# A change to a kernel

A Trainium2 kernel in raw Bass for eight cores. Each change is traced through the code before it is run; then its result is given, and at the end why.

## The inputs

From the reference program:

~~~python
kernel_name = 'mk_recurrent_d1_jaxref_2048_9c1908'
def setup_inputs(seed: int = 0):
    np.random.seed(seed)
    _w = jnp.asarray
    def _L0_attn_setup():
        import jax, jax.numpy as jnp
        import numpy as np
        B, T, FEATS, HEAD = (2, 2048, 2048, 16)
        DIM_HEAD = FEATS // HEAD
        EPS = float(jnp.finfo(jnp.float32).eps)
        def _rms_norm(u, g):
            return u * jax.lax.rsqrt(jnp.mean(u * u, axis=-1, keepdims=True) + EPS) * g
        key = jax.random.key(seed)
        kx, kw = jax.random.split(key)
        x = jax.random.normal(kx, (B, T, FEATS), dtype=jnp.float32)
        W = jax.random.normal(kw, (FEATS, FEATS), dtype=jnp.float32) / np.sqrt(FEATS)
        g1 = jnp.ones((DIM_HEAD,), dtype=jnp.float32)
        g2 = jnp.ones((DIM_HEAD,), dtype=jnp.float32)
        g3 = jnp.ones((DIM_HEAD,), dtype=jnp.float32)
        return {'x': x, 'W': W, 'g1': g1, 'g2': g2, 'g3': g3}
    _L0_attn_in = _L0_attn_setup()
    def _L0_ffn_setup():
        import jax, jax.numpy as jnp
        import numpy as np
        HIDDEN = 2048
        INTER = 8192
        B, S = (4, 1024)
        def _qmatmul(x, w_int8, scale):
            y = jnp.einsum('bsh,ho->bso', x, w_int8.astype(x.dtype))
            return y * scale
        key = jax.random.key(seed)
        ks = jax.random.split(key, 7)
        x = jax.random.normal(ks[0], (B, S, HIDDEN), dtype=jnp.float32)
        w_gate = jax.random.randint(ks[1], (HIDDEN, INTER), -128, 128, dtype=jnp.int32).astype(jnp.int8)
        w_up = jax.random.randint(ks[2], (HIDDEN, INTER), -128, 128, dtype=jnp.int32).astype(jnp.int8)
        w_down = jax.random.randint(ks[3], (INTER, HIDDEN), -128, 128, dtype=jnp.int32).astype(jnp.int8)
        s_gate = jax.random.uniform(ks[4], (INTER,), dtype=jnp.float32) * 0.02 + 0.001
        s_up = jax.random.uniform(ks[5], (INTER,), dtype=jnp.float32) * 0.02 + 0.001
        s_down = jax.random.uniform(ks[6], (HIDDEN,), dtype=jnp.float32) * 0.02 + 0.001
        return {'x': x, 'w_gate': w_gate, 'w_up': w_up, 'w_down': w_down, 's_gate': s_gate, 's_up': s_up, 's_down': s_down}
    _L0_ffn_in = _L0_ffn_setup()
    _d = {
        "L0_attn_x": _L0_attn_in["x"],
        "L0_attn_W": _L0_attn_in["W"],
        "L0_attn_g1": _L0_attn_in["g1"],
        "L0_attn_g2": _L0_attn_in["g2"],
        "L0_attn_g3": _L0_attn_in["g3"],
        "L0_ffn_w_gate": _L0_ffn_in["w_gate"],
        "L0_ffn_w_up": _L0_ffn_in["w_up"],
        "L0_ffn_w_down": _L0_ffn_in["w_down"],
        "L0_ffn_s_gate": _L0_ffn_in["s_gate"],
        "L0_ffn_s_up": _L0_ffn_in["s_up"],
        "L0_ffn_s_down": _L0_ffn_in["s_down"],
    }
    _x0 = _d["L0_attn_x"]
    _d["L0_attn_x"] = jax.random.normal(jax.random.fold_in(jax.random.key(seed), 1), (4, 2048, 2048), dtype=_x0.dtype)
    del _x0
    return _d
~~~

## The kernel

This version passes the check below. Parts that the changes do not touch are left out, as marked.

~~~python
import numpy as np
import ml_dtypes
import concourse.bass as bass
import concourse.mybir as mybir
from concourse.bass_utils import run_bass_kernel_spmd
from contextlib import ExitStack
F32 = mybir.dt.float32
BF16 = mybir.dt.bfloat16
I8 = mybir.dt.int8
AF = mybir.ActivationFunctionType
AX = mybir.AxisListType
ALU = mybir.AluOpType
KB = 1024
NTB = 16
NH = 16
NT = 2048
NC = 2048
ITOT = 8192
SEMAPHORES = (
    "ident_in", "small_in", "consts_set", "gq_set",
    "x_in0", "x_in1", "x_in2",
    "ln_part", "ln_mean", "ln_set", "ln_rstd", "xn_set", "xn_turned", "xnT_set",
# ... lines 23 to 25 left out
    "cs_done", "cs_copied", "s_all", "rs_set", "f_out", "f_in", "z_set", "y_done", "y_set",
    "early_gate", "early_up", "early_clamped", "early_exp", "early_inv", "early_gated", "early_fused",
# ... lines 28 to 31 left out
def build():
    nc = bass.Bass("TRN2", target_bir_lowering=False)
    x_in = nc.dram_tensor("x_in", [NT, NC], F32, kind="ExternalInput")
    wt_in = nc.dram_tensor("wt_in", [NC, NC], F32, kind="ExternalInput")
    ws_in = nc.dram_tensor("ws_in", [NC, NC], F32, kind="ExternalInput")
    g1_in = nc.dram_tensor("g1_in", [128, 1], F32, kind="ExternalInput")
    g2_in = nc.dram_tensor("g2_in", [128, 1], F32, kind="ExternalInput")
    g3_in = nc.dram_tensor("g3_in", [128, 1], F32, kind="ExternalInput")
    wgu_in = nc.dram_tensor("wgu_in", [64, 128, 2, 16, 128], I8, kind="ExternalInput")
    wd_in = nc.dram_tensor("wd_in", [64, 128, 4, 512], I8, kind="ExternalInput")
    sg_in = nc.dram_tensor("sg_in", [128, 64], F32, kind="ExternalInput")
    su_in = nc.dram_tensor("su_in", [128, 64], F32, kind="ExternalInput")
    sd_in = nc.dram_tensor("sd_in", [1, NC], F32, kind="ExternalInput")
    id_in = nc.dram_tensor("id_in", [128, 128], BF16, kind="ExternalInput")
    out_hbm = nc.dram_tensor("out", [1024, NC], F32, kind="ExternalOutput")
    f_dram = nc.dram_tensor("f_dram", [NH, 1024], F32, kind="Internal")
    s_dram = nc.dram_tensor("s_dram", [1024, NC], BF16, kind="Internal")
    base = (nc.sbuf_base + 31) & ~31
    def sb(name, shape, dtype, off):
        return nc.alloc_sbuf_tensor_at(name, shape, dtype, offset=base + off)
# ... lines 52 to 54 left out
    E = sb("E", [128, 24, 1024], BF16, 96 * KB)
# ... lines 56 to 74 left out
    f_bc = [sb(f"f_bc{i}", [128, 1024], F32, 144 * KB + i * 4 * KB) for i in range(2)]
    early_e = sb("early_e", [128, 512], F32, 152 * KB)
    early_g = sb("early_g", [128, 512], F32, 154 * KB)
# ... lines 78 to 81 left out
    sml = 200 * KB
# ... lines 83 to 89 left out
    rS = [sb(f"rS{i}", [128, 16], F32, sml + o) for i, o in enumerate((512, 2880))]
    shift = sb("shift", [128, 2], F32, sml + 576)
# ... lines 92 to 95 left out
    sgv = sb("sgv", [128, 64], F32, sml + 1024)
    suv = sb("suv", [128, 64], F32, sml + 1280)
    ident = sb("ident", [128, 128], BF16, sml + 1536)
    gr1 = sb("gr1", [128, 128], F32, sml + 1792)
    gr2 = sb("gr2", [128, 128], F32, sml + 2304)
    with ExitStack() as ctx:
        PS = ctx.enter_context(nc.psum_tensor("PS", [128, 4096], F32))
        sem = {n: ctx.enter_context(nc.semaphore(n)) for n in SEMAPHORES}
        x_ld = [sem["x_in0"], sem["x_in1"], sem["x_in2"]]
        wt_ld = [ctx.enter_context(nc.semaphore(f"wt_in{i}")) for i in range(8)]
        ws_ld = [ctx.enter_context(nc.semaphore(f"ws_in{i}")) for i in range(16)]
        wgu_ld = [ctx.enter_context(nc.semaphore(f"wgu_in{i}")) for i in range(4)]
        wd_ld = [ctx.enter_context(nc.semaphore(f"wd_in{i}")) for i in range(8)]
        xr_ld = [ctx.enter_context(nc.semaphore(f"xr_in{i}")) for i in range(4)]
        sb_ld = [ctx.enter_context(nc.semaphore(f"sb_in{i}")) for i in range(4)]
        o_st = [ctx.enter_context(nc.semaphore(f"out_st{i}")) for i in range(2)]
# ... lines 112 to 114 left out
        UNITS = ([(tb, q) for q in range(4) for tb in range(4)]
                 + [(tb, q) for tb in range(4, 14) for q in range(4)]
                 + [(14, 0), (14, 1), (15, 0), (15, 1), (14, 2), (14, 3), (15, 2), (15, 3)])
        def unit_bank(i):
            return 512 * ((i + 2) % 6)
        def turned_behind(i):
            if 12 <= i < 56:
                return ((4 + (i - 12) // 4, (i - 12) % 4),)
            if i in (56, 57):
                return ((15, 2 * (i - 56)), (15, 2 * (i - 56) + 1))
            return ()
        SLOTS = 24
        def row_block(row):
            return (row + 8) % 16
        def slot_of(s):
            if s < 16:
                return 8 + s // 2, 8 * (s % 2)
            return s - 16, 0
        def e_slot(h, row):
            return (16 * h + row) % 24
        LATE_ROWS = 5
        EARLY = 20
        LATE_Y = (0,) * 5 + (2,) * 5 + (0,) * 14
        MAIN_Y = (0,) * 14 + (3, 3, 3, 1, 1, 1, 1, 3, 3, 3)
        FILL = (3,) * 5 + (1,) * 5 + (3,) * 4 + (0,) * 10
        def wgu_place(blk):
            return 2 + blk % 2 if blk < 10 else (blk - 8) % 4
        def wgu_loads(blk):
            return sum(wgu_place(b) == wgu_place(blk) for b in range(blk + 1))
        def fuse_at(blk):
            if blk < 4:
                return fuse_a[:, blk, :]
            if blk < 6:
                return fuse_b[:, blk - 4, :]
            if blk < 8:
                return fuse_c[:, blk - 6, :]
            return fuse_d[:, (1, 3, 0, 2)[blk - 8] if blk < 12 else blk - 8, :]
        def early_bank(u):
            return 512 * (4, 0, 2, 4, 0)[u - 15] if u >= 15 else 2048
        WS_ORDER = tuple(range(1, 16)) + (0,)
        def ws_half(fc, half):
            if 1 <= fc < 7 or fc == 15:
                return rn[:, 2 * min(fc, 7) + half, 1024:2048]
            return ws[fc - 7 if fc else 8][:, 1024 * half:1024 * (half + 1)]
        @block.tensor
        def pe(t):
            t.wait_ge(sem["ident_in"], 16)
            def turn_xn(tb, grp):
                t.wait_ge(sem["xn_set"], tb + 1)
                if 4 * tb + grp >= 2:
                    t.wait_ge(sem["xnT_set"], 4 * tb + grp - 1)
                bank = 6 + grp % 2
                for kk in range(4):
                    k = grp * 4 + kk
                    mm = t.matmul(
                        PS[:, bank * 512 + kk * 128: bank * 512 + (kk + 1) * 128],
                        xn_t[tb % 2][:, 128 * k:128 * (k + 1)], ident[:, :],
                        start=True, stop=True)
                mm.then_inc(sem["xn_turned"], 1)
            for tb in range(4):
                for grp in range(4):
                    turn_xn(tb, grp)
            for i, (tb, q) in enumerate(UNITS):
# ... lines 178 to 181 left out
                for k in range(16):
# ... lines 183 to 186 left out
                    mm = t.matmul(PS[:, pofs:pofs + 512], lhsT,
                                  whT[:, k, 512 * q:512 * (q + 1)],
                                  start=(k == 0), stop=(k == 15))
                mm.then_inc(sem["w_done"], 1)
                for tile, grp in turned_behind(i):
                    turn_xn(tile, grp)
            def y_matmul(h, m):
                row, n = divmod(m, 2)
                if n == 0:
                    t.wait_ge(sem["z_set"], 16 * h + row + 1)
                if m == 0 and h >= 1:
                    t.wait_ge(sem["y_set"], h)
                mm = t.matmul(PS[:, 3072 + 512 * n:3584 + 512 * n],
                              rn[:, h, 128 * row_block(row):128 * (row_block(row) + 1)],
                              E[:, e_slot(h, row), 512 * n:512 * (n + 1)],
                              start=(row == 0), stop=(row == 15))
                if m == 31:
                    mm.then_inc(sem["y_done"], 1)
            def early_matmul(u, m):
                blk, half = divmod(u, 2)
                up, k = divmod(m, 16)
                pofs = early_bank(u) + 512 * up
                if m == 0:
                    t.wait_ge(wgu_ld[wgu_place(blk)], 16 * wgu_loads(blk))
                    if u <= 15:
                        t.wait_ge(sem["cs_copied"], u + 1)
                    if u >= 1:
                        t.wait_ge(sem["early_clamped"], u if u <= 15 else u - 2)
                elif m == 16 and u >= 1:
                    t.wait_ge(sem["early_fused"], u if u <= 15 else u - 2)
                mm = t.matmul(PS[:, pofs:pofs + 512], wgu[wgu_place(blk)][:, up, k, :],
                              xnT_lo[:, k, 512 * half:512 * (half + 1)],
                              start=(k == 0), stop=(k == 15))
                if m == 15:
                    mm.then_inc(sem["early_gate"], 1)
                elif m == 31:
                    mm.then_inc(sem["early_up"], 1)
            t.wait_ge(sem["consts_set"], 3)
            for h in range(NH):
                t.wait_ge(sem["rnTq_set"], h + 1)
                late, main, fill = 2 * (16 - LATE_ROWS), 0, 0
                for s in range(SLOTS):
# ... lines 229 to 232 left out
                    if SLOTS * h + s >= 2:
                        t.wait_ge(sem["exp_done"], SLOTS * h + s - 1)
                    rb, first = slot_of(s)
                    for n in range(2):
                        mm = t.matmul(
# ... lines 238 to 240 left out
                            start=True, stop=True)
                    mm.then_inc(sem["att_done"], 1)
                    if 17 <= s <= 20:
                        if s == 17 and h >= 1:
                            t.wait_ge(sem["early_clamped"], h)
# ... lines 246 to 250 left out
                        if s == 20:
                            mm.then_inc(sem["cs_done"], 1)
                    if h >= 1:
                        for m in range(fill, fill + FILL[s]):
                            early_matmul(h - 1, m)
                        fill += FILL[s]
                    if h >= 2:
                        for m in range(late, late + LATE_Y[s]):
                            y_matmul(h - 2, m)
                        late += LATE_Y[s]
                    if h >= 1:
                        for m in range(main, main + MAIN_Y[s]):
                            y_matmul(h - 1, m)
                        main += MAIN_Y[s]
            t.wait_ge(sem["exp_done"], SLOTS * NH)
            for m in range(32):
                early_matmul(15, m)
            for m in range(2 * (16 - LATE_ROWS), 32):
                y_matmul(NH - 2, m)
            for u in (16, 17):
                for m in range(32):
                    early_matmul(u, m)
            for u in (18, 19):
                for m in range(8 * (u - 18), 8 * (u - 17)):
                    y_matmul(NH - 1, m)
                for m in range(32):
                    early_matmul(u, m)
            for m in range(16, 32):
                y_matmul(NH - 1, m)
            t.wait_ge(sem["early_fused"], EARLY)
            for tb in range(8):
                pofs = (tb % 2) * 2048
                if tb >= 2:
                    t.wait_ge(sem["s_staged"], tb - 1)
                for fc in WS_ORDER:
                    if tb == 0:
                        t.wait_ge(ws_ld[fc], 32)
                        if fc == 15:
                            t.wait_ge(sem["y_set"], NH)
                    lhsT = rn[:, fc, 128 * tb:128 * (tb + 1)]
                    for n in range(4):
                        mm = t.matmul(
                            PS[:, pofs + 512 * n:pofs + 512 * (n + 1)],
                            lhsT, ws_half(fc, n // 2)[:, 512 * (n % 2):512 * (n % 2 + 1)],
                            start=(fc == 1), stop=(fc == 0))
                mm.then_inc(sem["s_done"], 1)
            for u in range(EARLY, 128):
                blk, half = divmod(u, 2)
# ... lines 299 to 317 left out
            for oc in range(4):
# ... lines 319 to 333 left out
                for rt in range(8):
                    for q in range(12, 16):
# ... lines 336 to 347 left out
                        elif rt == 7:
                            mm.then_inc(sem["dn_group"], 1)
        @block.vector
        def dve(v):
            def gains():
                v.wait_ge(sem["small_in"], 112)
                v.tensor_mul(gv[:, 2:3], gv[:, 0:1], gv[:, 1:2]).then_inc(sem["gq_set"], 1)
                v.wait_ge(sem["gq_set"], 1)
                v.tensor_scalar_mul(gv[:, 2:3], gv[:, 2:3], 0.08838834764831843).then_inc(sem["gq_set"], 1)
                v.tensor_mul(gr1[:, :], gr1[:, :], gr2[:, :]).then_inc(sem["shift_max"], 1)
                v.wait_ge(sem["shift_max"], 1)
                v.tensor_scalar_mul(gr2[:, :], gr1[:, :], -1.0).then_inc(sem["shift_max"], 1)
                v.wait_ge(sem["shift_max"], 2)
                v.tensor_tensor(gr1[:, :], gr1[:, :], gr2[:, :], ALU.max).then_inc(sem["shift_max"], 1)
                v.wait_ge(sem["shift_max"], 3)
                v.reduce_max(shift[:, 0:1], gr1[:, :], axis=AX.X).then_inc(sem["shift_max"], 1)
                v.wait_ge(sem["shift_max"], 4)
                v.tensor_scalar(shift[:, 0:1], shift[:, 0:1], -(128.0 ** 0.5), 64.0,
                                ALU.mult, ALU.add).then_inc(sem["shift_set"], 1)
                v.wait_ge(sem["shift_set"], 1)
                v.tensor_scalar_min(shift[:, 1:2], shift[:, 0:1], 0.0).then_inc(sem["shift_set"], 1)
            def stats(tb):
                v.wait_ge(x_ld[tb % 3], 16 * (tb // 3 + 1))
                for c in range(4):
                    v.bn_stats(ln_part[tb % 2][:, c, :],
                               x_t[tb % 3][:, 512 * c:512 * (c + 1)]).then_inc(sem["ln_part"], 1)
                v.wait_ge(sem["ln_part"], 4 * tb + 4)
                if tb >= 2:
                    v.wait_ge(sem["xn_set"], tb - 1)
                v.bn_aggr(ln_mv[tb % 2][:, :], ln_part[tb % 2][:, :, :]).then_inc(sem["ln_mean"], 1)
                v.wait_ge(sem["ln_mean"], tb + 1)
                v.tensor_scalar_mul(ln_mv[tb % 2][:, 0:1], ln_mv[tb % 2][:, 0:1],
                                    -1.0).then_inc(sem["ln_set"], 1)
            def sums(i):
                v.wait_ge(sem["w_sq"], i + 1)
                v.reduce_sum(rmsS[i % 2][:, :],
                             bass.AP(w_sq[i % 2], 0, [[512, 128], [128, 4], [1, 128]]),
                             axis=AX.X).then_inc(sem["w_red"], 1)
            def norm(i):
                tb, q = UNITS[i]
                v.wait_ge(sem["w_rs"], 2 * i + 2)
                v.tensor_tensor(
                    bass.AP(rn, 4 * q * 2048 + tb * 128, [[32768, 128], [2048, 4], [1, 128]]),
                    bass.AP(PS, unit_bank(i), [[4096, 128], [128, 4], [1, 128]]),
                    bass.AP(rsv[i % 2], 0, [[8, 128], [1, 4], [0, 128]]),
                    ALU.mult).then_inc(sem["rn_set"], 1)
# ... lines 394 to 402 left out
            def turned_and_scaled(h):
                v.wait_ge(rnT_ld[h % 2], 16 * (h // 2 + 1))
                v.tensor_scalar_mul(rnTq[h % 2][:, :, :], rnT[h % 2][:, :, :],
                                    gv[:, 2:3]).then_inc(sem["rnTq_set"], 1)
            def row_sums(h):
                v.wait_ge(sem["exp_done"], SLOTS * (h + 1))
                v.wait_ge(sem["cs_copied"], h + 1)
                v.tensor_add(Sc[:, :], S1[h % 2][:, :], S2[h % 2][:, :]).then_inc(sem["s_all"], 1)
                v.wait_ge(sem["s_all"], h + 1)
                v.reciprocal(rS[h % 2][:, :], Sc[:, :]).then_inc(sem["rs_set"], 1)
            def scale_row(h, row):
                if row == 0:
                    v.wait_ge(sem["f_in"], 16 * (h + 1))
                    v.wait_ge(sem["rs_set"], h + 1)
                rb = row_block(row)
                v.scalar_tensor_tensor(
                    E[:, e_slot(h, row), :], f_bc[h % 2][:, :], rS[h % 2][:, rb:rb + 1],
                    E[:, e_slot(h, row), :], ALU.add, ALU.mult).then_inc(sem["z_set"], 1)
            def result(h):
                v.wait_ge(sem["y_done"], h + 1)
                v.tensor_scalar_mul(rn[:, h, 0:1024], PS[:, 3072:4096],
                                    gv[:, 3:4]).then_inc(sem["y_set"], 1)
            def early_clamp(u):
                blk, pofs = u // 2, early_bank(u)
                v.wait_ge(sem["early_gate"], u + 1)
                if u >= 1:
                    v.wait_ge(sem["early_fused"], u)
                v.tensor_scalar(early_g[:, :], PS[:, pofs:pofs + 512], sgv[:, blk:blk + 1], -80.0,
                                ALU.mult, ALU.max).then_inc(sem["early_clamped"], 1)
            def early_gate(u):
                v.wait_ge(sem["early_exp"], u + 1)
                v.tensor_scalar_add(early_e[:, :], early_e[:, :], 1.0).then_inc(sem["early_inv"], 1)
                v.wait_ge(sem["early_inv"], 2 * u + 1)
                v.reciprocal(early_e[:, :], early_e[:, :]).then_inc(sem["early_inv"], 1)
                v.wait_ge(sem["early_inv"], 2 * u + 2)
                v.tensor_mul(early_g[:, :], early_g[:, :],
                             early_e[:, :]).then_inc(sem["early_gated"], 1)
            def early_product(u):
                blk, half = divmod(u, 2)
                pofs = early_bank(u) + 512
                v.wait_ge(sem["early_gated"], u + 1)
                v.wait_ge(sem["early_up"], u + 1)
                v.scalar_tensor_tensor(
                    fuse_at(blk)[:, 512 * half:512 * (half + 1)], PS[:, pofs:pofs + 512],
                    suv[:, blk:blk + 1], early_g[:, :],
                    ALU.mult, ALU.mult).then_inc(sem["early_fused"], 1)
            turned_and_scaled(0)
            norm(63)
            for h in range(NH):
                if h >= 1:
                    row_sums(h - 1)
                if h >= 2:
                    for row in range(16 - LATE_ROWS, 16):
                        scale_row(h - 2, row)
                if h >= 1:
                    early_clamp(h - 1)
                    scale_row(h - 1, 0)
                    scale_row(h - 1, 1)
                    early_gate(h - 1)
                if h >= 2:
                    result(h - 2)
                if h >= 1:
                    scale_row(h - 1, 2)
                    scale_row(h - 1, 3)
                    early_product(h - 1)
                    for row in range(4, 7):
                        scale_row(h - 1, row)
                if h + 1 < NH:
                    if h >= 1:
                        v.wait_ge(sem["att_done"], SLOTS * h)
                    turned_and_scaled(h + 1)
                if h >= 1:
                    for row in range(7, 10):
                        scale_row(h - 1, row)
                v.wait_ge(sem["cs_done"], h + 1)
                v.tensor_copy(S2[h % 2][:, 0:8], PS[:, 2048:2056]).then_inc(sem["cs_copied"], 1)
                if h >= 1:
                    scale_row(h - 1, 10)
            row_sums(NH - 1)
            for row in range(16 - LATE_ROWS, 16):
                scale_row(NH - 2, row)
            early_clamp(15)
            early_gate(15)
            early_product(15)
            result(NH - 2)
            early_clamp(16)
            early_gate(16)
            for row in range(4):
                scale_row(NH - 1, row)
            early_product(16)
            for u in (17, 18, 19):
                early_clamp(u)
                early_gate(u)
                early_product(u)
                for row in range(4 * (u - 16), 4 * (u - 15)):
                    scale_row(NH - 1, row)
            result(NH - 1)
            for tb in range(8):
# ... lines 501 to 503 left out
                v.tensor_copy(s_stage[tb % 2][:, :],
                              PS[:, (tb % 2) * 2048:(tb % 2) * 2048 + 2048]).then_inc(sem["s_staged"], 1)
            for u in range(EARLY, 128):
                blk, half = divmod(u, 2)
                pu = (u % 4) * 1024 + 512
                v.wait_ge(sem["gu_done"], u - EARLY + 1)
                v.wait_ge(sem["silu_set"], u - EARLY + 1)
                if u == 80:
                    v.wait_ge(s_st[0], 64)
# ... lines 513 to 518 left out
            def scale_bank(i):
                oc, rt = divmod(i, 8)
                v.wait_ge(sem["dn_done"], i + 1)
                if i >= 2:
                    v.wait_ge(sem["dn_out"], i - 1)
                v.tensor_tensor(dsc[i % 2][:, :], PS[:, 512 * rt:512 * (rt + 1)],
                                sd_bc[:, 512 * oc:512 * (oc + 1)],
                                ALU.mult).then_inc(sem["dn_scaled"], 1)
            def gate_and_add(i):
                v.wait_ge(sem["dn_silu"], i + 1)
                v.wait_ge(sb_ld[i % 4], 16 * (i // 4 + 1))
                v.tensor_tensor(dsc[i % 2][:, :], dsl[i % 2][:, :], s_sb[i % 4][:, :],
                                ALU.mult).then_inc(sem["dn_gated"], 1)
                v.wait_ge(xr_ld[i % 4], 16 * (i // 4 + 1))
                if i >= 2:
                    v.wait_ge(o_st[i % 2], 16 * (i // 2))
                v.wait_ge(sem["dn_gated"], i + 1)
                v.tensor_tensor(outs_t[i % 2][:, :], dsc[i % 2][:, :], xr_t[i % 4][:, :],
                                ALU.add).then_inc(sem["dn_out"], 1)
# ... lines 538 to 544 left out
        def act(s):
# ... lines 546 to 554 left out
            def normalize(tb):
                mv, sc = ln_mv[tb % 2], ln_sb[tb % 2]
                s.wait_ge(sem["ln_set"], tb + 1)
                s.activation(sc[:, 0:1], mv[:, 1:2], AF.Ln, bias=eps[:, 0:1],
                             scale=1.0).then_inc(sem["ln_rstd"], 1)
                s.wait_ge(sem["ln_rstd"], 3 * tb + 1)
                s.activation(sc[:, 0:1], sc[:, 0:1], AF.Exp, bias=0.0,
                             scale=-0.5).then_inc(sem["ln_rstd"], 1)
                s.wait_ge(sem["ln_rstd"], 3 * tb + 2)
                s.activation(sc[:, 1:2], mv[:, 0:1], AF.Identity, bias=0.0,
                             scale=sc[:, 0:1]).then_inc(sem["ln_rstd"], 1)
                s.wait_ge(sem["ln_rstd"], 3 * tb + 3)
                if tb >= 2:
                    s.wait_ge(sem["xn_turned"], 4 * (tb - 1))
                s.activation(xn_t[tb % 2][:, :], x_t[tb % 3][:, :], AF.Identity,
                             bias=sc[:, 1:2], scale=sc[:, 0:1]).then_inc(sem["xn_set"], 1)
            def root(i):
                s.wait_ge(sem["w_red"], i + 1)
                if i >= 2:
                    s.wait_ge(sem["rn_set"], i - 1)
                s.activation(rsv[i % 2][:, 0:4], rmsS[i % 2][:, :], AF.Ln, bias=eps[:, 1:2],
                             scale=1.0).then_inc(sem["w_rs"], 1)
                s.wait_ge(sem["w_rs"], 2 * i + 1)
                s.activation(rsv[i % 2][:, 0:4], rsv[i % 2][:, 0:4], AF.Exp, bias=0.0,
                             scale=-0.5).then_inc(sem["w_rs"], 1)
            def copy_xnT(tb, grp):
                bank = 6 + grp % 2
                s.wait_ge(sem["xn_turned"], 4 * tb + grp + 1)
                dst = (xnT_lo[:, 4 * grp:4 * (grp + 1), 128 * tb:128 * (tb + 1)] if tb < 8
                       else xnT_t[tb % 2][:, 4 * grp:4 * (grp + 1), :])
                s.copy(dst, PS[:, bank * 512:(bank + 1) * 512]).then_inc(sem["xnT_set"], 1)
# ... lines 586 to 589 left out
            for i in range(64):
# ... lines 591 to 594 left out
                s.activation(w_sq[i % 2][:, :], PS[:, pofs:pofs + 512], AF.Square,
                             bias=0.0, scale=128.0 ** -0.5).then_inc(sem["w_sq"], 1)
                for tile, grp in turned_behind(i):
                    copy_xnT(tile, grp)
# ... lines 599 to 604 left out
            def early_exp(u):
                s.wait_ge(sem["early_clamped"], u + 1)
                s.activation(early_e[:, :], early_g[:, :], AF.Exp, bias=0.0,
                             scale=-1.0).then_inc(sem["early_exp"], 1)
            for h in range(NH):
                for sl in range(SLOTS):
                    rb, first = slot_of(sl)
                    scores = PS[:, 1024 * (sl % 2):1024 * (sl % 2 + 1)]
                    s.wait_ge(sem["att_done"], SLOTS * h + sl + 1)
                    if first:
                        dst, total = scores, S2[h % 2][:, rb:rb + 1]
# ... lines 616 to 619 left out
                    if h >= 1 and sl == 8:
                        early_exp(h - 1)
            for u in range(15, EARLY):
                early_exp(u)
            for u in range(EARLY, 128):
# ... lines 625 to 629 left out
                s.activation(silu_t[u % 2][:, :], PS[:, pg:pg + 512], AF.Silu,
                             bias=0.0, scale=sgv[:, blk:blk + 1]).then_inc(sem["silu_set"], 1)
            for i in range(32):
                s.wait_ge(sem["dn_scaled"], i + 1)
                if i >= 2:
                    s.wait_ge(sem["dn_gated"], i - 1)
                s.activation(dsl[i % 2][:, :], dsc[i % 2][:, :], AF.Silu,
                             bias=0.0, scale=1.0).then_inc(sem["dn_silu"], 1)
        @block.sync
        def sp_queue(y):
# ... lines 640 to 647 left out
            y.wait_ge(sem["xn_set"], NTB)
            def turn(h):
                y.dma_start_transpose(
                    out=rnT[h % 2][:, :, :], in_=rn[:, h, :]).then_inc(rnT_ld[h % 2], 16)
            turn(0)
            for h in range(NH + 1):
                if h >= 1:
                    y.wait_ge(sem["rs_set"], h)
                    y.dma_start(out=bass.AP(f_dram, 1024 * (h - 1), [[1, 128], [128, 8]]),
                                in_=rS[(h - 1) % 2][:, 0:8],
                                allow_slow_non_contiguous=True).then_inc(sem["f_out"], 16)
                    y.wait_ge(sem["f_out"], 16 * h)
                    if h >= 3:
                        y.wait_ge(sem["z_set"], 16 * (h - 2))
                    y.dma_start(out=f_bc[(h - 1) % 2][:, :],
                                in_=bass.AP(f_dram, 1024 * (h - 1),
                                            [[0, 128], [1, 1024]])).then_inc(sem["f_in"], 16)
                    y.wait_ge(sem["f_in"], 16 * h)
                if h + 1 < NH:
                    if h >= 1:
                        y.wait_ge(sem["att_done"], SLOTS * h)
                    turn(h + 1)
# ... lines 670 to 674 left out
            y.wait_ge(s_st[1], 64)
            y.wait_ge(sem["gu_done"], 128 - EARLY)
            y.dma_start(out=sd_bc[:, :],
                        in_=bass.AP(sd_in, 0, [[0, 128], [1, 2048]])).then_inc(sem["sd_in"], 16)
            def load_x_and_s(i):
                oc, rt = divmod(i, 8)
                y.dma_start(out=xr_t[i % 4][:, :],
                            in_=x_in[128 * rt:128 * (rt + 1),
                                     512 * oc:512 * (oc + 1)]).then_inc(xr_ld[i % 4], 16)
                y.dma_start(out=s_sb[i % 4][:, :],
                            in_=s_dram[128 * rt:128 * (rt + 1),
                                       512 * oc:512 * (oc + 1)]).then_inc(sb_ld[i % 4], 16)
# ... lines 687 to 711 left out
            g.wait_ge(sem["att_done"], 1)
            def load_wgu(blk):
                if blk >= 2:
                    g.wait_ge(wgu_ld[wgu_place(blk)], 16 * (wgu_loads(blk) - 1))
                g.dma_start(out=wgu[wgu_place(blk)][:, :, :, :],
                            in_=wgu_in[blk, :, :, :, :]).then_inc(wgu_ld[wgu_place(blk)], 16)
            def load_ws(fc):
                for half in range(2):
                    g.dma_start(out=ws_half(fc, half),
                                in_=ws_in[128 * fc:128 * (fc + 1),
                                          1024 * half:1024 * (half + 1)]).then_inc(ws_ld[fc], 16)
# ... lines 723 to 725 left out
                g.wait_ge(sem["early_up"], 2 * i + 2)
                load_wgu(i + 2)
                g.wait_ge(sem["y_set"], 2 * i + 2)
                if i >= 1:
                    load_ws(i)
            g.wait_ge(sem["att_done"], SLOTS * NH)
            for fc in range(7, 11):
                load_ws(fc)
            g.wait_ge(sem["early_up"], 16)
            load_wgu(9)
            g.wait_ge(sem["y_done"], NH - 1)
            for fc in range(11, 15):
                load_ws(fc)
            g.wait_ge(sem["early_up"], 18)
            load_wgu(10)
            g.wait_ge(sem["early_up"], EARLY)
            load_wgu(11)
            g.wait_ge(sem["y_done"], NH)
# ... lines 744 to 762 left out
_NC_CACHE = {}
def _get_nc():
    if "nc" not in _NC_CACHE:
        _NC_CACHE["nc"] = build()
    return _NC_CACHE["nc"]
def kernel(L0_attn_x, L0_attn_W, L0_attn_g1, L0_attn_g2, L0_attn_g3,
# ... lines 769 to 771 left out
    W = np.ascontiguousarray(np.asarray(L0_attn_W, dtype=np.float32))
# ... lines 773 to 786 left out
    sgv = np.ascontiguousarray(sg.reshape(64, 128).T)
    suv = np.ascontiguousarray(su.reshape(64, 128).T)
    ident = np.eye(128).astype(ml_dtypes.bfloat16)
# ... lines 790 to 810 left out
~~~

## The check

Each version is built for the chip and then run in the instruction-level simulator with its race detector on. The run must end, and the outputs must be finite and agree with the reference within bounds. A version can fail by a data race, a semaphore race, a deadlock, NaN or inf, wrong values, a read of memory that it has not written, or a refusal by the build. The simulator fills memory that was never written with NaN and refuses most reads of bytes that still belong to an earlier tile.

## Change 1, to the kernel above

~~~diff
--- before.py
+++ after.py
@@ -23,8 +23,8 @@
     "w_done", "w_sq", "w_red", "w_rs", "rn_set",
     "shift_max", "shift_set",
     "rnT_in0", "rnT_in1", "rnTq_set", "att_done", "exp_done",
-    "cs_done", "cs_copied", "s_all", "rs_set", "f_out", "f_in", "z_set", "y_done", "y_set",
-    "early_gate", "early_up", "early_clamped", "early_exp", "early_inv", "early_gated", "early_fused",
+    "cs_done", "cs_copied", "s_all", "rs_set", "sel_set", "f_high", "f_set", "f_turned", "frow_set", "f_spread", "fbc_set", "z_set", "y_done", "y_set",
+    "early_gate", "early_up", "early_tanh", "early_gated", "early_fused",
     "s_done", "s_staged", "s_out0", "s_out1",
     "sd_in", "gu_done", "silu_set", "fuse_set",
     "dn_group", "dn_done", "dn_scaled", "dn_silu", "dn_gated", "dn_out",
@@ -44,7 +44,6 @@
     sd_in = nc.dram_tensor("sd_in", [1, NC], F32, kind="ExternalInput")
     id_in = nc.dram_tensor("id_in", [128, 128], BF16, kind="ExternalInput")
     out_hbm = nc.dram_tensor("out", [1024, NC], F32, kind="ExternalOutput")
-    f_dram = nc.dram_tensor("f_dram", [NH, 1024], F32, kind="Internal")
     s_dram = nc.dram_tensor("s_dram", [1024, NC], BF16, kind="Internal")
     base = (nc.sbuf_base + 31) & ~31
     def sb(name, shape, dtype, off):
@@ -72,7 +71,9 @@
     xnT_t = [sb(f"xnT_t{i}", [128, 16, 128], BF16, 184 * KB + i * 4 * KB) for i in range(2)]
     rnT = [sb(f"rnT{i}", [128, 16, 128], BF16, 160 * KB + i * 4 * KB) for i in range(2)]
     rnTq = [sb(f"rnTq{i}", [128, 16, 128], BF16, 168 * KB + i * 4 * KB) for i in range(2)]
-    f_bc = [sb(f"f_bc{i}", [128, 1024], F32, 144 * KB + i * 4 * KB) for i in range(2)]
+    f_bc = sb("f_bc", [128, 1024], F32, 144 * KB)
+    sel = sb("sel", [16, 8, 128], BF16, 148 * KB)
+    frow = sb("frow", [16, 128], BF16, 150 * KB)
     early_e = sb("early_e", [128, 512], F32, 152 * KB)
     early_g = sb("early_g", [128, 512], F32, 154 * KB)
     ws = [sb(f"ws{i}", [128, 2048], BF16, o * KB) for i, o in enumerate(
@@ -88,6 +89,7 @@
     S2 = [sb(f"S2_{i}", [128, 16], F32, sml + 320 + 64 * i) for i in range(2)]
     Sc = sb("Sc", [128, 16], F32, sml + 448)
     rS = [sb(f"rS{i}", [128, 16], F32, sml + o) for i, o in enumerate((512, 2880))]
+    f_hl = sb("f_hl", [128, 16], BF16, sml + 2944)
     shift = sb("shift", [128, 2], F32, sml + 576)
     ones_c = sb("ones_c", [128, 1], BF16, sml)
     eps = sb("eps", [128, 2], F32, sml + 32)
@@ -97,6 +99,8 @@
     suv = sb("suv", [128, 64], F32, sml + 1280)
     ident = sb("ident", [128, 128], BF16, sml + 1536)
     gr1 = sb("gr1", [128, 128], F32, sml + 1792)
+    hsg = sb("hsg", [128, 16], F32, sml + 2816)
+    hgu = sb("hgu", [128, 16], F32, sml + 2976)
     gr2 = sb("gr2", [128, 128], F32, sml + 2304)
     with ExitStack() as ctx:
         PS = ctx.enter_context(nc.psum_tensor("PS", [128, 4096], F32))
@@ -132,11 +136,9 @@
             return s - 16, 0
         def e_slot(h, row):
             return (16 * h + row) % 24
-        LATE_ROWS = 5
         EARLY = 20
-        LATE_Y = (0,) * 5 + (2,) * 5 + (0,) * 14
-        MAIN_Y = (0,) * 14 + (3, 3, 3, 1, 1, 1, 1, 3, 3, 3)
-        FILL = (3,) * 5 + (1,) * 5 + (3,) * 4 + (0,) * 10
+        Y = (0,) * 8 + (2,) * 16
+        FILL = (3,) * 8 + (1,) * 8 + (0,) * 8
         def wgu_place(blk):
             return 2 + blk % 2 if blk < 10 else (blk - 8) % 4
         def wgu_loads(blk):
@@ -150,7 +152,7 @@
                 return fuse_c[:, blk - 6, :]
             return fuse_d[:, (1, 3, 0, 2)[blk - 8] if blk < 12 else blk - 8, :]
         def early_bank(u):
-            return 512 * (4, 0, 2, 4, 0)[u - 15] if u >= 15 else 2048
+            return 512 * (4, 0, 2, 0, 4)[u - 15] if u >= 15 else 2048
         WS_ORDER = tuple(range(1, 16)) + (0,)
         def ws_half(fc, half):
             if 1 <= fc < 7 or fc == 15:
@@ -194,8 +196,8 @@
                 row, n = divmod(m, 2)
                 if n == 0:
                     t.wait_ge(sem["z_set"], 16 * h + row + 1)
-                if m == 0 and h >= 1:
-                    t.wait_ge(sem["y_set"], h)
+                if m == 0:
+                    t.wait_ge(sem["fbc_set"], h + 1)
                 mm = t.matmul(PS[:, 3072 + 512 * n:3584 + 512 * n],
                               rn[:, h, 128 * row_block(row):128 * (row_block(row) + 1)],
                               E[:, e_slot(h, row), 512 * n:512 * (n + 1)],
@@ -210,10 +212,10 @@
                     t.wait_ge(wgu_ld[wgu_place(blk)], 16 * wgu_loads(blk))
                     if u <= 15:
                         t.wait_ge(sem["cs_copied"], u + 1)
-                    if u >= 1:
-                        t.wait_ge(sem["early_clamped"], u if u <= 15 else u - 2)
+                    else:
+                        t.wait_ge(sem["early_gated"], (15, 15, 17, 16)[u - 16])
                 elif m == 16 and u >= 1:
-                    t.wait_ge(sem["early_fused"], u if u <= 15 else u - 2)
+                    t.wait_ge(sem["early_fused"], u if u <= 15 else (15, 15, 17, 16)[u - 16])
                 mm = t.matmul(PS[:, pofs:pofs + 512], wgu[wgu_place(blk)][:, up, k, :],
                               xnT_lo[:, k, 512 * half:512 * (half + 1)],
                               start=(k == 0), stop=(k == 15))
@@ -221,10 +223,26 @@
                     mm.then_inc(sem["early_gate"], 1)
                 elif m == 31:
                     mm.then_inc(sem["early_up"], 1)
+            def turn_f(h):
+                t.wait_ge(sem["f_set"], h + 1)
+                if h >= 1:
+                    t.wait_ge(sem["early_fused"], h)
+                t.matmul(PS[0:16, 2560:2688], f_hl[:, :], ident[:, :],
+                         start=True, stop=True).then_inc(sem["f_turned"], 1)
+            def spread_f(h):
+                t.wait_ge(sem["frow_set"], h + 1)
+                if h >= 1:
+                    t.wait_ge(sem["y_set"], h)
+                else:
+                    t.wait_ge(sem["sel_set"], 1)
+                for jb in range(8):
+                    mm = t.matmul(PS[:, 3072 + 128 * jb:3072 + 128 * (jb + 1)], sel[:, jb, :],
+                                  frow[:, :], start=True, stop=True)
+                mm.then_inc(sem["f_spread"], 1)
             t.wait_ge(sem["consts_set"], 3)
             for h in range(NH):
                 t.wait_ge(sem["rnTq_set"], h + 1)
-                late, main, fill = 2 * (16 - LATE_ROWS), 0, 0
+                main, fill = 0, 0
                 for s in range(SLOTS):
                     if h == 0 and s < 2:
                         t.wait_ge(sem["rn_set"], 60 + 2 * s)
@@ -242,7 +260,7 @@
                     mm.then_inc(sem["att_done"], 1)
                     if 17 <= s <= 20:
                         if s == 17 and h >= 1:
-                            t.wait_ge(sem["early_clamped"], h)
+                            t.wait_ge(sem["early_gated"], h)
                         for jb in range(2 * (s - 17), 2 * (s - 16)):
                             for row in range(8):
                                 mm = t.matmul(PS[:, 2048 + jb:2049 + jb],
@@ -251,36 +269,33 @@
                         if s == 20:
                             mm.then_inc(sem["cs_done"], 1)
                     if h >= 1:
+                        if s == 1:
+                            turn_f(h - 1)
+                        elif s == 3:
+                            spread_f(h - 1)
                         for m in range(fill, fill + FILL[s]):
                             early_matmul(h - 1, m)
+                        for m in range(main, main + Y[s]):
+                            y_matmul(h - 1, m)
                         fill += FILL[s]
-                    if h >= 2:
-                        for m in range(late, late + LATE_Y[s]):
-                            y_matmul(h - 2, m)
-                        late += LATE_Y[s]
-                    if h >= 1:
-                        for m in range(main, main + MAIN_Y[s]):
-                            y_matmul(h - 1, m)
-                        main += MAIN_Y[s]
+                        main += Y[s]
             t.wait_ge(sem["exp_done"], SLOTS * NH)
+            turn_f(NH - 1)
             for m in range(32):
+                if m == 8:
+                    spread_f(NH - 1)
                 early_matmul(15, m)
-            for m in range(2 * (16 - LATE_ROWS), 32):
-                y_matmul(NH - 2, m)
-            for u in (16, 17):
+            for u in range(16, 20):
                 for m in range(32):
                     early_matmul(u, m)
-            for u in (18, 19):
-                for m in range(8 * (u - 18), 8 * (u - 17)):
+                for m in range(8 * (u - 16), 8 * (u - 15)):
                     y_matmul(NH - 1, m)
-                for m in range(32):
-                    early_matmul(u, m)
-            for m in range(16, 32):
-                y_matmul(NH - 1, m)
             t.wait_ge(sem["early_fused"], EARLY)
             for tb in range(8):
                 pofs = (tb % 2) * 2048
-                if tb >= 2:
+                if tb == 1:
+                    t.wait_ge(sem["early_fused"], EARLY)
+                elif tb >= 2:
                     t.wait_ge(sem["s_staged"], tb - 1)
                 for fc in WS_ORDER:
                     if tb == 0:
@@ -366,6 +381,9 @@
                                 ALU.mult, ALU.add).then_inc(sem["shift_set"], 1)
                 v.wait_ge(sem["shift_set"], 1)
                 v.tensor_scalar_min(shift[:, 1:2], shift[:, 0:1], 0.0).then_inc(sem["shift_set"], 1)
+                v.tensor_scalar_mul(hsg[:, :], sgv[:, 0:16], 0.5).then_inc(sem["gq_set"], 1)
+                v.wait_ge(sem["gq_set"], 3)
+                v.tensor_mul(hgu[:, :], hsg[:, :], suv[:, 0:16]).then_inc(sem["gq_set"], 1)
             def stats(tb):
                 v.wait_ge(x_ld[tb % 3], 16 * (tb // 3 + 1))
                 for c in range(4):
@@ -410,33 +428,42 @@
                 v.tensor_add(Sc[:, :], S1[h % 2][:, :], S2[h % 2][:, :]).then_inc(sem["s_all"], 1)
                 v.wait_ge(sem["s_all"], h + 1)
                 v.reciprocal(rS[h % 2][:, :], Sc[:, :]).then_inc(sem["rs_set"], 1)
+                v.wait_ge(sem["rs_set"], h + 1)
+                if h >= 1:
+                    v.wait_ge(sem["f_turned"], h)
+                v.tensor_copy(f_hl[:, 0:8], rS[h % 2][:, 0:8]).then_inc(sem["f_high"], 1)
+                v.wait_ge(sem["f_high"], h + 1)
+                v.tensor_sub(f_hl[:, 8:16], rS[h % 2][:, 0:8],
+                             f_hl[:, 0:8]).then_inc(sem["f_set"], 1)
+            def rows_of_f(h):
+                v.wait_ge(sem["f_turned"], h + 1)
+                if h >= 1:
+                    v.wait_ge(sem["f_spread"], h)
+                v.tensor_copy(frow[:, :], PS[0:16, 2560:2688]).then_inc(sem["frow_set"], 1)
+            def keep_f(h):
+                v.wait_ge(sem["f_spread"], h + 1)
+                if h >= 1:
+                    v.wait_ge(sem["z_set"], 16 * h)
+                v.tensor_copy(f_bc[:, :], PS[:, 3072:4096]).then_inc(sem["fbc_set"], 1)
             def scale_row(h, row):
                 if row == 0:
-                    v.wait_ge(sem["f_in"], 16 * (h + 1))
-                    v.wait_ge(sem["rs_set"], h + 1)
+                    v.wait_ge(sem["fbc_set"], h + 1)
                 rb = row_block(row)
                 v.scalar_tensor_tensor(
-                    E[:, e_slot(h, row), :], f_bc[h % 2][:, :], rS[h % 2][:, rb:rb + 1],
+                    E[:, e_slot(h, row), :], f_bc[:, :], rS[h % 2][:, rb:rb + 1],
                     E[:, e_slot(h, row), :], ALU.add, ALU.mult).then_inc(sem["z_set"], 1)
             def result(h):
                 v.wait_ge(sem["y_done"], h + 1)
                 v.tensor_scalar_mul(rn[:, h, 0:1024], PS[:, 3072:4096],
                                     gv[:, 3:4]).then_inc(sem["y_set"], 1)
-            def early_clamp(u):
-                blk, pofs = u // 2, early_bank(u)
-                v.wait_ge(sem["early_gate"], u + 1)
+            def early_gate(u):
+                pofs = early_bank(u)
+                v.wait_ge(sem["early_tanh"], u + 1)
                 if u >= 1:
                     v.wait_ge(sem["early_fused"], u)
-                v.tensor_scalar(early_g[:, :], PS[:, pofs:pofs + 512], sgv[:, blk:blk + 1], -80.0,
-                                ALU.mult, ALU.max).then_inc(sem["early_clamped"], 1)
-            def early_gate(u):
-                v.wait_ge(sem["early_exp"], u + 1)
-                v.tensor_scalar_add(early_e[:, :], early_e[:, :], 1.0).then_inc(sem["early_inv"], 1)
-                v.wait_ge(sem["early_inv"], 2 * u + 1)
-                v.reciprocal(early_e[:, :], early_e[:, :]).then_inc(sem["early_inv"], 1)
-                v.wait_ge(sem["early_inv"], 2 * u + 2)
-                v.tensor_mul(early_g[:, :], early_g[:, :],
-                             early_e[:, :]).then_inc(sem["early_gated"], 1)
+                v.scalar_tensor_tensor(
+                    early_g[:, :], early_e[:, :], 1.0, PS[:, pofs:pofs + 512],
+                    ALU.add, ALU.mult).then_inc(sem["early_gated"], 1)
             def early_product(u):
                 blk, half = divmod(u, 2)
                 pofs = early_bank(u) + 512
@@ -444,57 +471,49 @@
                 v.wait_ge(sem["early_up"], u + 1)
                 v.scalar_tensor_tensor(
                     fuse_at(blk)[:, 512 * half:512 * (half + 1)], PS[:, pofs:pofs + 512],
-                    suv[:, blk:blk + 1], early_g[:, :],
+                    hgu[:, blk:blk + 1], early_g[:, :],
                     ALU.mult, ALU.mult).then_inc(sem["early_fused"], 1)
             turned_and_scaled(0)
             norm(63)
+            v.tensor_tensor(sel[:, :, :], bass.AP(ident, 0, [[128, 16], [1, 8], [0, 128]]),
+                            bass.AP(ident, 8, [[128, 16], [1, 8], [0, 128]]),
+                            ALU.add).then_inc(sem["sel_set"], 1)
             for h in range(NH):
                 if h >= 1:
                     row_sums(h - 1)
                 if h >= 2:
-                    for row in range(16 - LATE_ROWS, 16):
-                        scale_row(h - 2, row)
-                if h >= 1:
-                    early_clamp(h - 1)
-                    scale_row(h - 1, 0)
-                    scale_row(h - 1, 1)
-                    early_gate(h - 1)
-                if h >= 2:
                     result(h - 2)
                 if h >= 1:
-                    scale_row(h - 1, 2)
-                    scale_row(h - 1, 3)
-                    early_product(h - 1)
-                    for row in range(4, 7):
+                    rows_of_f(h - 1)
+                    keep_f(h - 1)
+                    for row in range(2):
+                        scale_row(h - 1, row)
+                    early_gate(h - 1)
+                    for row in range(2, 10):
                         scale_row(h - 1, row)
                 if h + 1 < NH:
                     if h >= 1:
                         v.wait_ge(sem["att_done"], SLOTS * h)
                     turned_and_scaled(h + 1)
                 if h >= 1:
-                    for row in range(7, 10):
+                    for row in range(10, 12):
+                        scale_row(h - 1, row)
+                    early_product(h - 1)
+                    for row in range(12, 15):
                         scale_row(h - 1, row)
                 v.wait_ge(sem["cs_done"], h + 1)
                 v.tensor_copy(S2[h % 2][:, 0:8], PS[:, 2048:2056]).then_inc(sem["cs_copied"], 1)
                 if h >= 1:
-                    scale_row(h - 1, 10)
+                    scale_row(h - 1, 15)
             row_sums(NH - 1)
-            for row in range(16 - LATE_ROWS, 16):
-                scale_row(NH - 2, row)
-            early_clamp(15)
-            early_gate(15)
-            early_product(15)
             result(NH - 2)
-            early_clamp(16)
-            early_gate(16)
-            for row in range(4):
-                scale_row(NH - 1, row)
-            early_product(16)
-            for u in (17, 18, 19):
-                early_clamp(u)
+            rows_of_f(NH - 1)
+            keep_f(NH - 1)
+            scale_row(NH - 1, 0)
+            for u in range(15, 20):
                 early_gate(u)
                 early_product(u)
-                for row in range(4 * (u - 16), 4 * (u - 15)):
+                for row in range(3 * (u - 15) + 1, 3 * (u - 15) + 4):
                     scale_row(NH - 1, row)
             result(NH - 1)
             for tb in range(8):
@@ -602,10 +621,14 @@
                     normalize((i - 9) // 4 + 4)
             root(63)
             s.wait_ge(sem["shift_set"], 2)
-            def early_exp(u):
-                s.wait_ge(sem["early_clamped"], u + 1)
-                s.activation(early_e[:, :], early_g[:, :], AF.Exp, bias=0.0,
-                             scale=-1.0).then_inc(sem["early_exp"], 1)
+            s.wait_ge(sem["gq_set"], 4)
+            def early_tanh(u):
+                blk, pofs = u // 2, early_bank(u)
+                s.wait_ge(sem["early_gate"], u + 1)
+                if u >= 1:
+                    s.wait_ge(sem["early_gated"], u)
+                s.activation(early_e[:, :], PS[:, pofs:pofs + 512], AF.Tanh, bias=0.0,
+                             scale=hsg[:, blk:blk + 1]).then_inc(sem["early_tanh"], 1)
             for h in range(NH):
                 for sl in range(SLOTS):
                     rb, first = slot_of(sl)
@@ -617,10 +640,10 @@
                         dst, total = E[:, e_slot(h, (rb + 8) % 16), :], S1[h % 2][:, rb:rb + 1]
                     s.activation(dst, scores, AF.Exp, bias=shift[:, 1:2], scale=1.0,
                                  accum_out=total).then_inc(sem["exp_done"], 1)
-                    if h >= 1 and sl == 8:
-                        early_exp(h - 1)
+                    if h >= 1 and sl == 6:
+                        early_tanh(h - 1)
             for u in range(15, EARLY):
-                early_exp(u)
+                early_tanh(u)
             for u in range(EARLY, 128):
                 blk, i = u // 2, u - EARLY
                 pg = (u % 4) * 1024
@@ -650,23 +673,10 @@
                 y.dma_start_transpose(
                     out=rnT[h % 2][:, :, :], in_=rn[:, h, :]).then_inc(rnT_ld[h % 2], 16)
             turn(0)
-            for h in range(NH + 1):
-                if h >= 1:
-                    y.wait_ge(sem["rs_set"], h)
-                    y.dma_start(out=bass.AP(f_dram, 1024 * (h - 1), [[1, 128], [128, 8]]),
-                                in_=rS[(h - 1) % 2][:, 0:8],
-                                allow_slow_non_contiguous=True).then_inc(sem["f_out"], 16)
-                    y.wait_ge(sem["f_out"], 16 * h)
-                    if h >= 3:
-                        y.wait_ge(sem["z_set"], 16 * (h - 2))
-                    y.dma_start(out=f_bc[(h - 1) % 2][:, :],
-                                in_=bass.AP(f_dram, 1024 * (h - 1),
-                                            [[0, 128], [1, 1024]])).then_inc(sem["f_in"], 16)
-                    y.wait_ge(sem["f_in"], 16 * h)
-                if h + 1 < NH:
-                    if h >= 1:
-                        y.wait_ge(sem["att_done"], SLOTS * h)
-                    turn(h + 1)
+            for h in range(1, NH):
+                if h >= 2:
+                    y.wait_ge(sem["att_done"], SLOTS * (h - 1))
+                turn(h)
             for tb in range(8):
                 y.wait_ge(sem["s_staged"], tb + 1)
                 y.dma_start(out=s_dram[128 * tb:128 * (tb + 1), :],
~~~

### Trace

1. Hunks in order.
 - Semaphore names: the f DMA and early exp names go; `sel_set`, `f_high`, `f_set`, `f_turned`, `frow_set`, `f_spread`, `fbc_set`, `early_tanh` come. `f_dram` goes.
 - SBUF: one `f_bc` (144 KB), `sel` (148 KB), `frow` (150 KB); `f_hl` at sml+2944, `hsg` 2816, `hgu` 2976.
 - Schedules `Y`, `FILL`, `early_bank`; waits of `y_matmul` and `early_matmul`.
 - PE: `turn_f` (bank 5), `spread_f` (banks 6, 7), column sums wait on `early_gated`, new tail.
 - Vector: `hsg`/`hgu`, `row_sums` tail, `rows_of_f`, `keep_f`, new gate and product, `sel`, new order.
 - Scalar: `early_tanh` after slot 6. SP: the f DMAs go, only `turn` remains.

2. Space. `f_bc` fills 144 to 148 KB; `sel` takes 8*128*2 = 2048 B, to 150 KB; `frow` 256 B; `early_e` starts at 152 KB. In the small area `gr2` ends at 2304+512 = 2816, `hsg` ends at 2880 where `rS[1]` begins, which ends at 2944; `f_hl` ends at 2976, `hgu` at 3040. No printed tensor overlaps. The offsets of `ws` are left out; loads 11 to 14 run after `y_done` 15, when E slots 16 to 23 (four 4 KB tiles) are free, and no printed line puts them on `f_bc`.

3. Is f computed right? `turn_f` gives row c, column p = `f_hl[p, c]`. `sel[p,jb,:] = ident[p,jb] + ident[p,8+jb]`, so `spread_f` gives column 128*jb+j = high[j,jb] + low[j,jb], about `rS[j,jb]` to 16 bits. The old DMA stored `rS[p,c]` at p + 128*c, the same layout. The values turned are already bf16, so `frow` loses nothing. K is 16 and both operands start at partition 0. Eight `start=True` matmuls share two banks, on disjoint columns; each clears bits but not data, as the Trainium skill's PSUM page states, and none accumulates.

4. Are `sel`'s inputs ready and its bytes free? Vector issues it after `norm(63)`, which waits `w_rs` 128, behind `w_red`, `w_sq` and unit 63's matmuls; PE waited `ident_in` first. So ident has landed and the projection's readers have finished. `spread_f(0)` waits `sel_set` 1.

5. Constants. `hsg` follows `small_in` 112 (seven loads), `hgu` waits `gq_set` 3, and Scalar waits 4. Vector's later read of `hgu` waits `early_gated`, behind `early_tanh`, behind that wait of 4. Algebra: 0.5*sg*su*g*u*(1+tanh(sg*g/2)) equals silu(sg*g)*su*u. The old clamp is unnecessary, since tanh saturates. `early_gate` has one PSUM input, legal on Vector.

6. Bank 4. Loop h: gate m 0..15 falls in slots 0 to 5 and m=0 waits `cs_copied` h. Tanh reads after `early_gate` h, then Vector's gate reads after `early_tanh` h. Column sums at slot 17 wait `early_gated` h. Every pair is separated; `early_e` is rewritten only after `early_gated` u, and `early_g` only after `early_fused` u.

7. Bank 5. Could `turn_f` overwrite an up product still being read? In loop h `turn_f(h-1)` waits `early_fused` h-1, so the product of u = h-2 is over. Could up m=16 overwrite the turned rows before Vector copies them? m=16 is in slot 5; `spread_f(h-1)` in slot 3 waits `frow_set` h, so the copy is over. At h=1, unit 63 also lay in bank 5 ((63+2)%6 = 5), but `f_set` 1 comes from Vector after `norm(63)` on its strict FIFO queue. Tail: turn, m 0..7, spread, m 16 keeps that order.

8. Banks 6 and 7. `spread_f(h-1)` waits `y_set` h-1, so the preceding result has been read. `y_matmul(h-1,0)` waits `fbc_set` h, so `keep_f` has read. The y wait removed on `y_set` is thus implied. `keep_f` waits `z_set` 16*(h-1) before rewriting the single `f_bc`; all 16 rows of the previous head were issued by the end of the prior iteration. `frow` waits `f_spread`; `f_hl` waits `f_turned`, and the subtraction waits `f_high`.

9. E reuse, since y moved. Scalar writes row r at slot 2r for r<8 and slot r+8 otherwise. Row 8 (slot 16) replaces head h-1's row 0, read by y in slot 8; row 15 (slot 23) replaces row 7, read in slot 15. Rows 0..7 replace head h-2's rows 8..15, read in loop h-1. PE matmuls complete in program order, as the Trainium skill's TensorE page states, so `att_done` covers those reads. The old late rows are no longer needed.

10. Deadlock over loop h. Vector: `row_sums(h-1)` needs `exp_done` 24h; `result(h-2)` needs y's slot 23 of loop h-1, whose row 15 is scaled after `cs_copied` of that loop, after slot 20. At slot 20 PE needs row 12, scaled before the `cs_done` wait. Good. Scalar's tanh after slot 6 needs slot 5, which needs spread in slot 3, which needs loop h-1's end and `turn_f` in slot 1. `early_product` needs `early_up` at slot 15, where y has reached row 7, scaled earlier. At slot 17 `early_gated` needs only tanh. No cycle appears.

11. Tail. Banks: u=15 in 4/5, 16 in 0/1, 17 in 2/3, 18 in 0/1, 19 in 4/5. Waits (15,15,17,16): u=18 requires u=16 gated and fused, u=19 requires u=15; both right. u=16 and 17 use score banks, free after `exp_done` 384. y rows: after u=16 rows 0..3, scaled after product 15; row 7 follows product 17, issued after u=17; row 10 follows product 18; rows 13..15 follow product 19. Each needed `early_up` precedes its y. Vector covers rows 0 and 1..15 exactly once.

12. After the tail, `early_fused` 20 guards banks 0 to 5, and `y_set` 16 at fc 15 of tb 0 guards banks 6 and 7 before tb 1. The doubled wait at tb 1 is harmless.

13. SP: `turn(h)` waits `att_done` 24*(h-1), identical to the former `turn(h+1)` under 24*h. `rS` loses its DMA reader. Before `rS[h%2]` is rewritten, `keep_f` has waited out the scales of two heads before. The f waits removed went with their transfers; `rs_set` is now waited inside `row_sums`.

14. No fault was found. The riskiest new access is the turned f in bank 5 between two up products; `t.wait_ge(sem["frow_set"], h + 1)` in slot 3 and `early_fused` in `turn_f` close it. What remains is unprinted aliasing. The forecast is a pass.

Verdict before the run: it passes the check (chance of passing: 85 in 100).

### Result

The version passed the check.

## Why change 1 passed

A near version read memory that it had not written, or went out of bounds:

~~~text
RuntimeError: Attempt to read data for sbuf tensor hgu_136 (id: 99) accessed memory that's potentially conflicting with
  - ln_part0_110 (line 50, 
~~~

From that version to this one:

~~~diff
--- before.py
+++ after.py
@@ -101,5 +101,5 @@
     gr1 = sb("gr1", [128, 128], F32, sml + 1792)
     hsg = sb("hsg", [128, 16], F32, sml + 2816)
-    hgu = sb("hgu", [128, 16], F32, sml + 704)
+    hgu = sb("hgu", [128, 16], F32, sml + 2976)
     gr2 = sb("gr2", [128, 128], F32, sml + 2304)
     with ExitStack() as ctx:
@@ -291,5 +291,4 @@
                 for m in range(8 * (u - 16), 8 * (u - 15)):
                     y_matmul(NH - 1, m)
-            t.wait_ge(sem["early_fused"], EARLY - 1)
             t.wait_ge(sem["early_fused"], EARLY)
             for tb in range(8):
~~~

The change places three new small tensors beside old ones at fixed offsets, and the place where it could most easily break is `hgu`. Vector writes it in `gains()` and reads it only much later, in `early_product`, as `hgu[:, blk:blk + 1]`. Its bytes must therefore stay untouched from that write to the last of those reads.

The line that keeps this right is `hgu = sb("hgu", [128, 16], F32, sml + 2976)`. `f_hl` starts at 2944 and takes 16*2 = 32 B, so it ends at 2976; `hgu` takes 64 B and ends at 3040. No printed tensor lies there.

The near version had `sml + 704`, so `hgu` covered 704 to 768. The message says that a read of `hgu` touched memory potentially conflicting with `ln_part0`. The message itself puts the two on shared bytes; `stats` writes that tensor through `bn_stats`. Its offset, and the order of the calls of `gains()` and `stats`, are in lines left out. The read was then of bytes belonging to another tensor, which the check refuses. The other line that differs, the extra wait for `EARLY - 1`, is implied by the wait for `EARLY` after it and plays no part.

The f exchange through bank 5 holds by `frow_set` before `spread_f`, and by `early_fused` before `turn_f`.

On a chip. No chip run of this version is shown, and a pass in the simulator leaves that open.

The trace in hindsight. The forecast was right. Step 2 decided the place where the near version failed: it added up `hsg` to 2880, `rS[1]` to 2944, `f_hl` to 2976 and `hgu` to 3040, and those sums hold.

Step 8's "all 16 rows of the previous head were issued by the end of the prior iteration" speaks of issue, not completion; the `z_set` wait it quotes supplies completion, so it stands. Step 11's row counts also hold: 3*(u-15)+1 to 3*(u-15)+3 gives rows 1 to 15. Its "rows 0..3, scaled after product 15" is false for row 0: `scale_row(NH - 1, 0)` stands before the loop, so row 0 is scaled before gate 15. The slip is harmless, since the row is only ready sooner.

The pass settles, for the simulator, the doubt left in step 14 about unprinted aliasing, and step 2's about the `ws` offsets. Those two rested on left-out lines.

To carry over. When a change adds a small tensor at a hand-chosen SBUF offset, add up its byte range against every neighbour, above all when it is written early and read only after later phases have written their own tensors.
